# A change to a kernel

A Trainium2 kernel in raw Bass. Each change is traced through the code before it is run; then its result is given, and at the end why.

## The inputs

The reference program's inputs, by name, type and shape:

~~~text
L0_attn_x: float32 [2, 1024, 512]
L0_attn_wq: float32 [512, 512]
L0_attn_bq: float32 [512]
L0_attn_wk: float32 [512, 512]
L0_attn_bk: float32 [512]
L0_attn_wv: float32 [512, 512]
L0_attn_bv: float32 [512]
L0_attn_wo: float32 [512, 512]
L0_attn_bo: float32 [512]
L0_ffn_W_router: float32 [512, 8]
L0_ffn_W_gate: float32 [512, 1376]
L0_ffn_W_up: float32 [512, 1376]
L0_ffn_W_down: float32 [1376, 512]
L0_ffn_sA_gate: float32 [512, 8]
L0_ffn_sB_gate: float32 [8, 1376]
L0_ffn_sA_up: float32 [512, 8]
L0_ffn_sB_up: float32 [8, 1376]
L0_ffn_sA_down: float32 [1376, 8]
L0_ffn_sB_down: float32 [8, 512]
L0_ffn_A_gate: float32 [8, 512, 8]
L0_ffn_B_gate: float32 [8, 8, 1376]
L0_ffn_A_up: float32 [8, 512, 8]
L0_ffn_B_up: float32 [8, 8, 1376]
L0_ffn_A_down: float32 [8, 1376, 8]
L0_ffn_B_down: float32 [8, 8, 512]
L0_ffn_expert_bias: float32 [8]
~~~

## The kernel

This version passes the check below. Parts that the changes do not touch are left out, as marked.

~~~python
import math
from contextlib import ExitStack
import concourse.bass as bass
from concourse import mybir
ALU = mybir.AluOpType
ACT = mybir.ActivationFunctionType
F32 = mybir.dt.float32
F32R = mybir.dt.float32r
P = 128
BATCH, SEQ, D = 2, 1024, 512
TOK = BATCH * SEQ
KD = D // P
TILES = TOK // P
TB = SEQ // P
GT = 4
GN = GT * P
GROUPS = TOK // GN
GB = GROUPS // BATCH
HEADS, DK = 16, 32
HC = P // DK
LO = DK // 2
E, R = 8, 8
TOP_K = 2
ER = E * R
DFF = 1376
FC = -(-DFF // P)
NZ = 2 * ER + 2 * R + E
NV = D + NZ
VA = 3 * P
AUG = DK + 1
UPW = 2 * KD * P
UPB = 2 * 2 * P
UPC = UPW + UPB
DNC = D + ER
DNB = DNC // ER
SHG = P // DK
# ... lines 37 to 44 left out
WQ_PART = {SPLIT_FROM + k: k for k in range(KD)}
WO_PART = {SPLIT_FROM + KD + k: k for k in range(KD)}
# ... lines 47 to 58 stand in the diff
            return ctx.enter_context(nc.semaphore(name))
        def sb(name, shape, dt=F32):
# ... lines 61 to 66 stand in the diff
        kvacc = sb("kvacc", [P, BATCH, KD, AUG])
        kvb = sb("kvb", [P, KD, DK])
        bo_b = sb("bo_b", [P, D])
        bq_c = sb("bq_c", [P, KD])
        nbq = sb("nbq", [P, KD])
        lomask = sb("lomask_sb", [P, 1])
        place = [-(-nc.sbuf_base // 32) * 32]
        def at(name, shape, dt=F32):
            size = 4 * math.prod(shape[1:])
            t = nc.alloc_sbuf_tensor_at(name, shape, dt, offset=place[0])
            place[0] += -(-size // 32) * 32
            assert place[0] <= nc.sbuf_usable_end, (name, place[0])
            return t
# ... lines 80 to 82 left out
        place[0] = up_at + 4 * WO_CHUNK * UPC
# ... lines 84 to 86 left out
        place[0] = up_at + 4 * X3_CHUNK * UPC
        x3a = at("x3a", [P, GT, 2, KD, P], F32R)
        assert place[0] <= up_at + 4 * WQ_CHUNK * UPC
# ... lines 90 to 95 stand in the diff
        m_h = at("m_h", [P, BATCH, KD, D], F32R)
# ... lines 97 to 102 stand in the diff
        assert place[0] == wq_at + 4 * 2 * KD * D
        qexp = at("qexp", [P, 2, GN])
# ... lines 105 to 109 left out
        qf = [qf_even, at("qf_odd", [P, KD, GN])]
        qn_h = at("qn_h", [P, KD, GN], F32R)
        qn_l = at("qn_l", [P, KD, GN], F32R)
        end_at = place[0]
# ... lines 114 to 116 left out
        hcol_at = place[0]
        hcol = at("hcol", [P, KD, DK])
        kcur = at("kcur", [P, BATCH, KD, DK])
        place[0] = m_l_at
        w_raw = at("w_raw", [P, 2, KD, D])
        raw_end = place[0]
        place[0] = end_at
# ... lines 124 to 128 left out
        place[0] = base
# ... lines 130 to 135 left out
        a_raw = at("a_raw", [P, KD, NZ])
# ... lines 137 to 143 stand in the diff
        assert place[0] <= qf_at
        place[0] = qf_at
        kf = at("kf", [P, 2, D])
        vf = at("vf", [P, 2, KD, HC, AUG])
        stage2_at = place[0]
        kvm = at("kvm", [P, BATCH, KD, P])
        place[0] = stage2_at
        xin = at("xin", [P, 2, D])
# ... lines 152 to 160 stand in the diff
        eb_b = at("eb_b", [P, E])
        earlier = at("earlier_sb", [P, E, E])
        zraw = at("zraw", [P, 2, NZ])
        rexp = at("rexp", [P, E])
# ... lines 165 to 167 left out
        gt = at("gt", [P, E, E])
        eq = at("eq", [P, E, E])
# ... lines 170 to 175 stand in the diff
        zt = at("zt", [P, 2 * 2, P], F32R)
        zmask = at("zmask_sb", [P, 1])
        assert place[0] <= hcol_at
        place[0] = zt4_at
        zt4 = zt[:].rearrange("p (a b) n -> p a b n", b=2)
        assert place[0] <= end_at, (place[0], end_at)
        place[0] = base
# ... lines 183 to 191 left out
        place[0] = max(place[0], qf_at)
        silu = at("silu", [P, GN])
        hf = at("hf", [P, GN])
        hid_h = at("hid_h", [P, 2, GN], F32R)
        hid_l = at("hid_l", [P, 2, GN], F32R)
# ... lines 197 to 204 stand in the diff
        bank += [ctx.enter_context(nc.psum_tensor(f"bank{i}", [P, 512], F32)) for i in range(4, 8)]
        ps_kvt, ps_m = bank[7], [[bank[4], bank[5], bank[3], bank[6]], bank[2:6]]
        ps_xt, ps_k, ps_kv, ps_zt = bank[0], bank[1], bank[2], bank[6]
        ps_va, ps_vz = bank[4][:, 0:VA], bank[5][:, 0:P + NZ]
        ps_z = bank[5][:, P:P + NZ]
        ps_q, ps_den, ps_exp, ps_att = [bank[0], bank[1]], bank[2], bank[2:6], [bank[6], bank[7]]
        ps_sh = bank[2:6]
        ps_out, ps_zd, ps_g, ps_u, ps_t = bank[0:4], bank[4], bank[5], bank[6], bank[7]
# ... lines 213 to 219 left out
        dene_done = sem("dene_done")
# ... lines 221 to 226 stand in the diff
        xt_ready = sem("xt_ready")
        xth_done = sem("xth_done")
        xtl_done = sem("xtl_done")
        k_ready = sem("k_ready")
        kb_done = sem("kb_done")
# ... lines 232 to 234 left out
        va_done = sem("va_done")
        vf_done = sem("vf_done")
        vz_ready = sem("vz_ready")
        zraw_done = sem("zraw_done")
        rexp_done = sem("rexp_done")
# ... lines 240 to 245 left out
        scr_xd = [sem("scr_x_even"), sem("scr_x_odd")]
# ... lines 247 to 255 left out
        vare_done = sem("vare_done")
# ... lines 257 to 280 left out
        q_ready = sem("q_ready")
        qrelu_done = sem("qrelu_done")
        qmax_done = sem("qmax_done")
# ... lines 284 to 290 left out
        exp_ready = sem("exp_ready")
        qn_done = sem("qn_done")
        qnh_done = sem("qnh_done")
        qnl_done = sem("qnl_done")
# ... lines 295 to 297 left out
        att_done = sem("att_done")
        att_out = sem("att_out")
# ... lines 300 to 307 left out
        g_ready = sem("g_ready")
        u_ready = sem("u_ready")
        silu_done = sem("silu_done")
        h_done = sem("h_done")
# ... lines 312 to 320 left out
        o_done = sem("o_done")
# ... lines 322 to 324 left out
        def wait(eng, s, value):
            if not isinstance(value, int) or value > 0:
                eng.wait_ge(s, value)
# ... lines 328 to 337 left out
        def ahead(t, n):
            return not isinstance(t, int) or t + n < TILES
        def store_half(eng, h):
            cols = slice(h * D // 2, (h + 1) * D // 2)
            eng.wait_ge(o_done, TILES + h)
            eng.dma_start(out[(TILES - 1) * P:TILES * P, cols], res[:, GT - 1, cols]).then_inc(out_done, 16)
        block = ctx.enter_context(nc.Block())
        @block.sync
# ... lines 346 to 361 stand in the diff
                sp.dma_start(x3a[:, bass.ds(j, 1)].rearrange("p t i k n -> p t (i k n)").bitcast(F32), scr_x[:, bass.ds(j, 1)]
# ... lines 363 to 366 left out
            def store_z(t):
                sp.wait_ge(zt_done, t + 1)
                sp.dma_start(scr_z[:, bass.ds(t, 1)], zt[:].rearrange("p (o k) n -> p o (k n)", o=1).bitcast(F32)
# ... lines 370 to 377 stand in the diff
            def load_up(c, done=up_in):
                sp.dma_start(up_raw[:, bass.ds(c, 1)], dram["ffn_up"][:, bass.ds(c, 1)]).then_inc(done, 16)
            def load_dn(c):
                sp.dma_start(dn_raw[:, bass.ds(c, 1)], dram["ffn_dn"][:, bass.ds(c, 1)]).then_inc(dn_in, 16)
# ... lines 382 to 403 left out
            for t in range(2 * GT + 2, TILES):
# ... lines 405 to 409 left out
                elif t == FC:
                    load_dn(FC - 2)
# ... lines 412 to 421 stand in the diff
                sp.dma_start(x4[:, bass.ds(g % 2, 1)].rearrange("p o t i k n -> p (o t) (i k n)").bitcast(F32),
                             scr_x[:, bass.ds(g * GT, GT)]).then_inc(x4_in, 16)
# ... lines 424 to 447 left out
            sp.wait_ge(q_ready, KD * 2)
# ... lines 449 to 460 stand in the diff
            z4_load(0)
            att_store(GROUPS - 2, True)
# ... lines 463 to 468 stand in the diff
                sp.dma_start(res[:], scr_att[bass.ds(g * GN, GN), :].rearrange("(j p) n -> p j n", p=P)).then_inc(res_in, 16)
            def store(g, js=range(GT)):
                for j in js:
                    sp.wait_ge(o_done, g * GT + j + 1)
# ... lines 473 to 495 left out
        def _(pool):
# ... lines 497 to 499 left out
            nc.gpsimd.memset(zst[:], 0.0)
# ... lines 501 to 511 stand in the diff
                def link(ins):
                    nonlocal done
                    done += 1
# ... lines 515 to 521 stand in the diff
                pool.wait_ge(ahead_done, t + 1)
                link(tt(eq[:], eq[:], earlier[:], ALU.mult))
                link(tt(gt[:], gt[:], eq[:], ALU.add))
                for h in (4, 2):
# ... lines 526 to 532 stand in the diff
                link(tt(ssum[:, 0:1], ssum[:, 0:1], ssum[:, 1:2], ALU.add))
                link(tt(ssum[:, 0:1], ssum[:, 0:1], eps[:], ALU.add))
                link(tt(ssum[:, 0:1], ssum[:, 0:1], lora_rank[:], ALU.mult))
# ... lines 536 to 543 stand in the diff
            pool.dma_start(eb_b[:], dram["ebias"].to_broadcast([P, E])).then_inc(consts_in, 16)
            pool.dma_start(earlier[:].rearrange("p a b -> p (a b)"),
# ... lines 546 to 562 stand in the diff
                    pool.wait_ge(x3r_in[j], 16 * (g + 1))
                    nc.gpsimd.tensor_tensor(x3r[:, j, :], x3r[:, j, :], bo_b[:], ALU.add).then_inc(xbo_done, 1)
# ... lines 565 to 572 left out
            residual(GROUPS - 1)
        @block.scalar
# ... lines 575 to 584 stand in the diff
                pst = ps_zt[:, 0:2 * P].rearrange("p (a n) -> p a n", a=2)
                round_to(zt4[:, :, 1], pst)
                round_to(zt4[0:ER, :, 0], pst[0:ER]).then_inc(zhi_done, 1)
# ... lines 588 to 591 left out
            def stage1(t, half, s):
                first = isinstance(t, int) and t == 0
# ... lines 594 to 598 left out
                wait(act, kf_done, t)
                nc.scalar.activation(kexp[:], krelu[:], ACT.Exp, scale=-1.0).then_inc(kexp_done, 1)
                if first:
                    store_tokens(0, 0)
# ... lines 603 to 628 stand in the diff
            act.wait_ge(a_in, 16)
            for k in range(0, KD, 2):
                round_to(a_h[:, k:k + 2], a_raw[:, k:k + 2]).then_inc(wseth_done, 1)
            tiles(act, stage1)
            def kvt_hi(b):
                act.wait_ge(kvt_ready, b + 1)
                wait(act, m_ready, b * KD)
                round_to(kvt_h[:].rearrange("p k n -> p (k n)"), ps_kvt[:]).then_inc(kvt_h_done, 1)
            def m_hi(b, cs):
                for c in cs:
                    act.wait_ge(m_ready, b * KD + c + 1)
# ... lines 640 to 651 stand in the diff
            def queries(g, cs=range(KD)):
                for c in cs:
                    query_relus(g, c)
                    query_exp(g, c)
# ... lines 656 to 698 left out
            queries(GROUPS - 1, (1, 2, 3))
            act.wait_ge(q_done, GROUPS * KD)
# ... lines 701 to 706 stand in the diff
                round_to(dn_h[:, s], dn_raw[:, bass.ds(c, 1), :].rearrange("p o (b n) -> p (o b) n", n=ER)).then_inc(dnh_done, 1)
            def chunk(n, c, s, first=False, last=False, before=None):
                start = isinstance(n, int) and n == 0
                if not last and not start:
                    split_up(c + 1, 1 - s, n)
                if before is not None:
                    lora_down_hi(before)
# ... lines 714 to 721 stand in the diff
                act.wait_ge(h_done, n + 2)
                round_to(hid_h[:, s, :], hf[:]).then_inc(hidh_done, 1)
# ... lines 724 to 750 left out
        def _(dve):
            def sub(dst, a, b):
# ... lines 753 to 772 stand in the diff
                nc.vector.tensor_tensor(acc, acc, ps_kv[:, 0:KD * AUG], ALU.add).then_inc(kvacc_done, 1)
# ... lines 774 to 788 left out
            def lora_weighted(t, s):
# ... lines 790 to 795 left out
                for a in range(2):
                    last = nc.vector.tensor_tensor(
# ... lines 798 to 806 left out
            def stage1(t, half, s):
# ... lines 808 to 814 stand in the diff
                    tokens_lo(t + 1, 1 - s)
# ... lines 816 to 822 left out
                if s == 0:
                    wait(dve, kv_ready, t)
                nc.vector.scalar_tensor_tensor(kf[:, s, :], kb[:], 0.0, kexp[:], ALU.max, ALU.add).then_inc(kf_done, 1)
# ... lines 826 to 832 stand in the diff
                nc.vector.tensor_copy(zraw[:, s], ps_z).then_inc(zraw_done, 1)
                if first:
                    dve.wait_ge(consts_in, 64)
                    nc.vector.tensor_scalar(nbq[:], bq_c[:], -1.0, None, ALU.mult).then_inc(nbq_done, 1)
# ... lines 837 to 842 left out
                if isinstance(t, int) and t in WO_PART:
                    k = WO_PART[t]
                    dve.wait_ge(woh_done, k + 1)
                    sub(wo_l[:, k], w_raw[:, 0, k], wo_h[:, k]).then_inc(wol_done, 1)
# ... lines 847 to 864 stand in the diff
            dve.sem_inc(kvacc_done, 1)
# ... lines 866 to 879 left out
            def m_lo(b, cs):
# ... lines 881 to 889 stand in the diff
            def attention(g, js, banks=ps_att):
# ... lines 891 to 925 left out
            def scaled(g, cs):
                for c in cs:
                    dve.wait_ge(exp_ready, g * KD + c + 1)
                    nc.vector.tensor_tensor(qf[g % 2][:, c, :], qf[g % 2][:, c, :], ps_exp[c][:], ALU.mult).then_inc(qn_done, 1)
            def normalised_lo(g, cs):
                for c in cs:
                    dve.wait_ge(qn_done, g * KD + c + 1)
                    dve.wait_ge(qnh_done, g * KD + c + 1)
# ... lines 934 to 939 stand in the diff
                if g == 1:
# ... lines 941 to 947 left out
                reciprocal_lo(g)
# ... lines 949 to 984 stand in the diff
            group(2)
            def split_dn(c, s, nth):
# ... lines 987 to 996 stand in the diff
                dve.wait_ge(silu_done, n + 2)
                dve.wait_ge(u_ready, n + 2)
                dve.wait_ge(hidl_done, n + 1)
                nc.vector.tensor_tensor(hf[:], ps_u[:], silu[:], ALU.mult).then_inc(h_done, 1)
                dve.wait_ge(h_done, n + 2)
                dve.wait_ge(hidh_done, n + 2)
                sub(hid_l[:, s, :], hf[:], hid_h[:, s, :]).then_inc(hidl_done, 1)
# ... lines 1004 to 1007 left out
            def lora_down_lo(g):
                dve.wait_ge(zdh_done, 2 * g + 1)
                sub(zd2[ER:2 * ER, :], zw[0:ER, :], zd1[0:ER, :]).then_inc(zdl_done, 1)
            def results(g, halves=False):
# ... lines 1012 to 1038 stand in the diff
            dve.sem_inc(hidl_done, 1)
            attention(GROUPS - 1, range(GT), ps_q)
            dve.wait_ge(att_done, TILES)
# ... lines 1042 to 1048 left out
        def _(pe):
# ... lines 1050 to 1054 left out
            def tile_of(dst, s, wh, wl, split_before=None, upper=None):
                for k in range(KD):
                    if split_before is not None:
                        pe.wait_ge(wsetl_done, split_before + k + 1)
                    if upper is not None and k == 2:
                        pe.wait_ge(wsetl_done, upper)
# ... lines 1061 to 1072 stand in the diff
                if s == 0:
# ... lines 1074 to 1087 left out
            def stage1(t, half, s):
                first = isinstance(t, int) and t == 0
# ... lines 1090 to 1105 stand in the diff
                tile_of(ps_vz, s, va_h[:, :, VA:], va_l[:, :, VA:], upper=2 * KD + 2 if first else None
                        ).then_inc(vz_ready, 1)
# ... lines 1108 to 1111 left out
            def keep_busy(dst, n):
                for _ in range(n):
# ... lines 1114 to 1121 stand in the diff
                wait(pe, kvt_l_done, b)
                for c in range(KD):
# ... lines 1124 to 1131 left out
            def queries(g, cs=range(KD)):
                if 0 in cs:
                    if g == 0:
                        pe.wait_ge(x3a_in, 16 * GT)
                        pe.wait_ge(wql_done, KD)
                    else:
# ... lines 1138 to 1144 stand in the diff
                        last = product(ps_q[c % 2][:], (wq_h[:, k, cols], wq_l[:, k, cols]), rhs,
                                       k == 0, k == KD - 1)
                    last.then_inc(q_ready, 1)
# ... lines 1148 to 1162 left out
            def attention(g, js, banks=ps_att):
                pe.wait_ge(qnl_done, (g + 1) * KD)
                for j in js:
# ... lines 1166 to 1168 left out
                    for c in range(KD):
                        rhs = [m[:, bass.ds(g // GB, 1), c, :].rearrange("p o n -> p (o n)") for m in (m_h, m_l)]
                        cols = slice(j * P, (j + 1) * P)
                        last = product(banks[j % 2][:], (qn_h[:, c, cols], qn_l[:, c, cols]), rhs, c == 0, c == KD - 1)
                    last.then_inc(att_ready, 1)
            def shared_down(g):
                cs = range((g - 1) * SHG, min(g * SHG, FC))
# ... lines 1176 to 1223 left out
            queries(2, (0,))
# ... lines 1225 to 1236 stand in the diff
                    product(dst[:], (up_h[:, s, cols], up_l[:, s, cols]), rhs, k == 0, False)
# ... lines 1238 to 1248 left out
            def down(g, n, s, first=False, last=False, final=False):
# ... lines 1250 to 1260 left out
                for j in range(GT):
                    if final and j == GT - 1:
                        lora_add(g, range(GT - 1))
                    cols = slice(j * P, (j + 1) * P)
# ... lines 1265 to 1308 left out
def kernel(**inputs):
# ... lines 1310 to 1314 left out
    attn = {k.split("_", 2)[2]: np.asarray(v) for k, v in inputs.items() if k.startswith("L0_attn_")}
# ... lines 1316 to 1353 left out
    for c in range(D):
        k, h = c // P, head[c] % HC
        headcol[c % P, k, h] = headcol[c % P, k, LO + h] = 1.0
        headrow[k * DK + h, c % P] = headrow[k * DK + LO + h, c % P] = 1.0
# ... lines 1358 to 1363 stand in the diff
        "bq": attn["bq"].reshape(KD, P).T,
# ... lines 1365 to 1373 left out
    dram, feeds = {}, {}
    for name, shape in INPUTS.items():
        feeds[f"in_{name}"] = np.ascontiguousarray(arrays[name])
        assert feeds[f"in_{name}"].shape == shape
        dram[name] = nc.dram_tensor(f"in_{name}", shape, F32, kind="ExternalInput").ap()
    out = nc.dram_tensor("out_0", (TOK, D), F32, kind="ExternalOutput").ap()
    scr_x = nc.dram_tensor("scr_x", (P, TILES, 2 * KD * P), F32, kind="Internal").ap()
# ... lines 1381 to 1386 stand in the diff
~~~

## The check

Each version is built for the chip and then run in the instruction-level simulator with its race detector on. The run must end, and the outputs must be finite and agree with the reference within bounds. A version can fail by a data race, a semaphore race, a deadlock, NaN or inf, wrong values, a read of memory that it has not written, or a refusal by the build. The simulator fills memory that was never written with NaN and refuses most reads of bytes that still belong to an earlier tile.

## Change 1, to the kernel above

~~~diff
--- before.py
+++ after.py
@@ -47,12 +47,12 @@
 WO_CHUNK, X3_CHUNK, WQ_CHUNK = 2, 5, 8
 ROUTE_STEPS = 10
 INPUTS = {
-    "x": (TOK, D), "wkT": (P, KD, D), "wvT": (P, KD, D), "wqT": (P, KD, D), "woT": (P, KD, D),
+    "x": (TOK, D), "xT": (P, TILES, KD, P), "wkT": (P, KD, D), "wvT": (P, KD, D), "wqT": (P, KD, D), "woT": (P, KD, D),
     "bk": (1, D), "bv": (P, KD, DK), "bo": (1, D), "bq": (P, KD), "a_all": (P, KD, NZ), "ebias": (1, E),
     "ffn_up": (P, FC, UPC), "ffn_dn": (P, FC, DNC), "b_dn": (P, 2, D), "sa_dn": (P, SHN, P), "sb_dn": (P, D),
     "ident": (P, P), "headmask": (P, HC), "headcol": (P, KD, DK), "lomask": (P, 1), "headrow": (P, P), "earlier": (1, E, E), "zmask": (P, 1),
 }
-def program(nc, dram, out, scr_x, scr_z, scr_att, scr_w):
+def program(nc, dram, out, scr_x, scr_z, scr_att, scr_w, scr_r):
     ctx = ExitStack()
     with ctx:
         def sem(name):
@@ -61,6 +61,7 @@
             return ctx.enter_context(nc.sbuf_tensor(name, shape, dt))
         ident = sb("ident_sb", [P, P])
         wtok = sb("wtok", [P, E, TILES])
+        rstd = sb("rstd", [P, TILES])
         bdn = sb("bdn", [P, 2, D], F32R)
         dn_raw = sb("dn_raw", [P, FC, DNC])
         sb_dn = sb("sb_dn_sb", [P, D])
@@ -90,6 +91,7 @@
         place[0] = up_at + 4 * WQ_CHUNK * UPC
         wq_h = at("wq_h", [P, KD, D], F32R)
         wq_l = at("wq_l", [P, KD, D], F32R)
+        rb_even = at("rb_even", [P, GN])
         assert place[0] <= base
         place[0] = base
         x3 = at("x3", [P, GT, 2, KD, P], F32R)
@@ -97,6 +99,8 @@
         wq_at = place[0]
         kvt_h = at("kvt_h", [P, KD, P], F32R)
         kvt_l = at("kvt_l", [P, KD, P], F32R)
+        rb = [rb_even, at("rb_odd", [P, GN])]
+        assert place[0] <= wq_at + 4 * UPC
         place[0] = wq_at + 4 * UPC
         den = at("den", [P, GN])
         qf_even = at("qf_even", [P, KD, GN])
@@ -137,7 +141,6 @@
         xt = at("xt", [P, 2, 2, KD, P], F32R)
         xt_h, xt_l = xt[:, :, 0], xt[:, :, 1]
         bk_b = at("bk_b", [P, D])
-        xn = at("xn", [P, D])
         assert place[0] <= m_l_at
         place[0] = raw_end
         kexp = at("kexp", [P, D])
@@ -152,9 +155,10 @@
         kb = at("kb", [P, D])
         krelu = at("krelu", [P, D])
         stats = at("stats", [P, 6])
-        mv = at("mv", [P, 2])
+        mv = at("mv", [P, 2, 2])
         vare = at("vare", [P, 1])
-        rstd = at("rstd", [P, 1])
+        rs = at("rs", [P, 2])
+        nrs = at("nrs", [P, 2])
         mhalf = at("mhalf", [P, 1])
         epsln, one, minus, eps, lora_rank = (at(n, [P, 1]) for n in ("epsln", "one", "minus", "eps", "lora_rank"))
         spare = at("spare", [P, 1])
@@ -170,6 +174,7 @@
         rank = at("rank", [P, E])
         sel = at("sel", [P, E])
         ssum = at("ssum", [P, 4])
+        xtr = at("xtr", [P, 2, KD, P])
         zt4_at = place[0]
         place[0] = x3r_at + 4 * 2 * D
         zst = at("zst", [P, 2, P])
@@ -197,8 +202,14 @@
         res = at("res", [P, GT, D])
         wexp = at("wexp", [P, GN])
         zw = at("zw", [P, GN])
+        zd_at = place[0]
         zd1 = at("zd1", [P, GN], F32R)
         zd2 = at("zd2", [P, GN], F32R)
+        rb_late = at("rb_late", [P, GROUPS - 1, GN])
+        assert place[0] <= hcol_at
+        place[0] = zd_at
+        assert zd_at == end_at
+        rb_first = at("rb_first", [P, GN])
         bank = [ctx.enter_context(nc.psum_tensor(f"bank{i}", [P, 512], F32)) for i in range(2)]
         pair = ctx.enter_context(nc.psum_tensor("bank23", [P, 2, 512], F32))
         bank += [pair[:, 0, :], pair[:, 1, :]]
@@ -221,6 +232,15 @@
         wseth_done = sem("wseth_done")
         wsetl_done = sem("wsetl_done")
         xin_in = [sem("xin_even"), sem("xin_odd")]
+        xtr_in = [sem("xtr_even"), sem("xtr_odd")]
+        rstd_done = sem("rstd_done")
+        rs_done = sem("rs_done")
+        scr_rd = sem("scr_rd")
+        rb_in = sem("rb_in")
+        rb_first_in = sem("rb_first_in")
+        rb_late_in = sem("rb_late_in")
+        qs_done = sem("qs_done")
+        gs_done = sem("gs_done")
         ln_stats = sem("ln_stats")
         ln_rstd = sem("ln_rstd")
         ln_done = sem("ln_done")
@@ -346,16 +366,25 @@
         def _(sp):
             def load_x(t, s):
                 sp.dma_start(xin[:, s, :], dram["x"][bass.ds(t * P, P), :]).then_inc(xin_in[s], 16)
+            def load_xt(t, s):
+                wait(sp, xtl_done, t - 1)
+                sp.dma_start(xtr[:, s:s + 1].rearrange("p o k n -> p o (k n)"),
+                             dram["xT"][:, bass.ds(t, 1)].rearrange("p o k n -> p o (k n)")).then_inc(xtr_in[s], 16)
+            def load_rb(dst, g, done, n=1):
+                sp.dma_start(dst, scr_r[:, g * GN:(g + n) * GN].to_broadcast([P, n * GN])).then_inc(done, 16)
             load_x(0, 0)
             sp.dma_start(ident[:], dram["ident"]).then_inc(ident_in, 16)
+            load_xt(0, 0)
             load_x(1, 1)
             for k in range(1, KD, 2):
                 sp.dma_start(w_raw[:, 0, k], dram["wkT"][:, k]).then_inc(wk_in[k], 16)
             for k in range(KD):
                 sp.dma_start(w_raw[:, 1, k], dram["wvT"][:, k]).then_inc(wv_in[k], 16)
+            load_xt(1, 1)
             sp.dma_start(a_raw[:], dram["a_all"]).then_inc(a_in, 16)
-            sp.wait_ge(ln_done, 1)
+            sp.wait_ge(ln_stats, 1)
             load_x(2, 0)
+            load_xt(2, 0)
             def x3a_load(j):
                 for s in range(2):
                     sp.wait_ge(scr_xd[s], 16 * (j + 1))
@@ -370,8 +399,9 @@
                              ).then_inc(scr_zd, 16)
             def stage1(t, s, more=True):
                 if more:
-                    sp.wait_ge(ln_done, t + 2)
+                    sp.wait_ge(ln_stats, t + 2)
                     load_x(t + 3, 1 - s)
+                    load_xt(t + 3, 1 - s)
             stage1(0, 0)
             for dst, name in ((hmask, "headmask"), (hcol, "headcol"), (hrow_raw, "headrow"), (lomask, "lomask"), (bv_b, "bv")):
                 sp.dma_start(dst[:], dram[name]).then_inc(s2_in, 16)
@@ -412,10 +442,17 @@
                     load_dn(FC - 1)
                 elif t < FC + 3:
                     load_up(t - FC - 1)
+                if t == TILES - 1:
+                    sp.wait_ge(rstd_done, TILES)
+                    sp.dma_start(scr_r.rearrange("e (t p) -> p (e t)", p=P), rstd[:], allow_slow_non_contiguous=True).then_inc(scr_rd, 16)
+            sp.wait_ge(scr_rd, 16)
+            load_rb(rb[0][:], 0, rb_in)
             sp.wait_ge(k_ready, TILES)
             x3_load(1)
             sp.wait_ge(kf_done, TILES)
             sp.dma_start(sa_dn[:], dram["sa_dn"]).then_inc(sa_in, 16)
+            sp.wait_ge(vz_ready, TILES)
+            load_rb(rb[1][:], 1, rb_in)
             for t in range(TILES - 3, TILES - 1):
                 store_z(t)
             def x4_load(g):
@@ -449,12 +486,16 @@
             for s in range(2):
                 sp.wait_ge(scr_xd[s], 16 * TILES // 2)
             x3_load(2)
+            sp.wait_ge(qs_done, KD)
+            load_rb(rb[0][:], 2, rb_in)
             sp.wait_ge(m_ready, BATCH * KD)
             for c in range(WO_CHUNK, X3_CHUNK):
                 load_up(c)
             att_store(0, True)
             sp.wait_ge(q_ready, KD * 3)
             x3_load(3)
+            sp.wait_ge(qs_done, KD * 2)
+            load_rb(rb[1][:], 3, rb_in)
             att_store(1, True)
             sp.wait_ge(q_ready, KD * GROUPS)
             x4_load(0)
@@ -463,6 +504,8 @@
             for c in range(WQ_CHUNK, FC):
                 load_up(c, up_late_in)
             att_store(GROUPS - 1, False)
+            sp.wait_ge(att_out, 16 * TILES)
+            load_rb(rb_late[:].rearrange("p g n -> p (g n)"), 1, rb_late_in, GROUPS - 1)
             sp.wait_ge(route_done, TILES)
             sp.dma_start(scr_w.rearrange("e (t p) -> p (e t)", p=P), wtok[:].rearrange("p e t -> p (e t)"), allow_slow_non_contiguous=True).then_inc(scr_wd, 16)
             def res_load(g):
@@ -501,11 +544,14 @@
             nc.gpsimd.memset(vf[:, :, :, :, DK:AUG], 1.0)
             nc.gpsimd.memset(mhalf[:], -0.5).then_inc(vare_done, 1)
             pool.wait_ge(vare_done, 1)
-            def rstd_of(t):
+            def rstd_of(t, s):
                 pool.wait_ge(ln_stats, t + 1)
-                nc.gpsimd.tensor_tensor(vare[:], mv[:, 1:2], epsln[:], ALU.add).then_inc(vare_done, 1)
+                nc.gpsimd.tensor_tensor(vare[:], mv[:, s, 1:2], epsln[:], ALU.add).then_inc(vare_done, 1)
                 pool.wait_ge(vare_done, t + 2)
-                nc.gpsimd.tensor_tensor(rstd[:], vare[:], mhalf[:], ALU.pow).then_inc(ln_rstd, 1)
+                nc.gpsimd.tensor_tensor(rs[:, s:s + 1], vare[:], mhalf[:], ALU.pow).then_inc(rs_done, 1)
+                pool.wait_ge(rs_done, t + 1)
+                nc.gpsimd.tensor_tensor(nrs[:, s:s + 1], rs[:, s:s + 1], minus[:], ALU.mult).then_inc(ln_rstd, 1)
+                nc.gpsimd.tensor_tensor(rstd[:, bass.ds(t, 1)], rs[:, s:s + 1], one[:], ALU.mult).then_inc(rstd_done, 1)
             tt = nc.gpsimd.tensor_tensor
             def links(t):
                 done = 0
@@ -515,7 +561,7 @@
                     ins.then_inc(route_step, 1)
                     pool.wait_ge(route_step, t * ROUTE_STEPS + done)
                 return link
-            def route(t, more=True):
+            def route(t, s, more=True):
                 link = links(t)
                 pool.wait_ge(rexp_done, t + 1)
                 tt(rden1[:], rexp[:], one[:].to_broadcast([P, E]), ALU.add).then_inc(rden1_done, 1)
@@ -526,7 +572,7 @@
                     link(tt(gt[:, :, 0:h], gt[:, :, 0:h], gt[:, :, h:2 * h], ALU.add))
                 tt(rank[:], gt[:, :, 0], gt[:, :, 1], ALU.add).then_inc(rank_done, 1)
                 if more:
-                    rstd_of(t + 3)
+                    rstd_of(t + 2, s)
                 pool.wait_ge(sel_done, t + 1)
                 link(tt(ssum[:, 0:4], sel[:, 0:4], sel[:, 4:8], ALU.add))
                 link(tt(ssum[:, 0:2], ssum[:, 0:2], ssum[:, 2:4], ALU.add))
@@ -536,8 +582,8 @@
                 link(tt(ssum[:, 0:1], ssum[:, 0:1], minus[:], ALU.pow))
                 tt(wtok[:, :, bass.ds(t, 1)].rearrange("p e o -> p (e o)"), sel[:], ssum[:, 0:1].to_broadcast([P, E]),
                    ALU.mult).then_inc(route_done, 1)
-            rstd_of(0)
-            rstd_of(1)
+            rstd_of(0, 0)
+            rstd_of(1, 1)
             pool.wait_ge(wk_in[KD - 1], 16)
             pool.dma_start(bk_b[:], dram["bk"].to_broadcast([P, D])).then_inc(bk_in, 16)
             pool.wait_ge(wv_in[1], 16)
@@ -546,17 +592,16 @@
                            dram["earlier"].rearrange("o a b -> o (a b)").to_broadcast([P, E * E])).then_inc(consts_in, 16)
             pool.dma_start(bq_c[:], dram["bq"]).then_inc(consts_in, 16)
             pool.dma_start(zmask[:], dram["zmask"]).then_inc(consts_in, 16)
-            rstd_of(2)
-            with pool.Fori(0, TILES - 3) as t:
-                route(t)
-            route(TILES - 3, more=False)
+            with pool.Fori(0, TILES // 2 - 1) as p:
+                route(2 * p, 0)
+                route(2 * p + 1, 1)
             def key_sums(b):
                 pool.wait_ge(kvacc_done, (b + 1) * TB // 2 + 1)
                 tt(kcur[:, b], hcol[:], kvacc[:, b, :, DK:AUG].to_broadcast([P, KD, DK]), ALU.mult).then_inc(kcur_done, 1)
             pool.wait_ge(s2_in, 16 * STAGE2_LOADS)
             key_sums(0)
-            route(TILES - 2, more=False)
-            route(TILES - 1, more=False)
+            route(TILES - 2, 0, more=False)
+            route(TILES - 1, 1, more=False)
             key_sums(1)
             def residual(g):
                 for j in range(GT):
@@ -575,10 +620,12 @@
         def _(act):
             def round_to(dst, src):
                 return nc.scalar.activation(dst, src, ACT.Copy)
+            def values_of(dst, src, s):
+                return nc.scalar.activation(dst, src, ACT.Copy, scale=rs[:, s:s + 1])
             def tokens_hi(t, s, uses):
-                act.wait_ge(xt_ready, t + 1)
+                act.wait_ge(ln_done, t + 1)
                 wait(act, scr_xd[s], 16 * uses)
-                round_to(xt_h[:, s].rearrange("p k n -> p (k n)"), ps_xt[:]).then_inc(xth_done, 1)
+                round_to(xt_h[:, s], xtr[:, s]).then_inc(xth_done, 1)
             def lora_out(t):
                 act.wait_ge(zt_ready, t + 1)
                 act.wait_ge(scr_zd, 16 * (t + 1))
@@ -603,26 +650,26 @@
                 if ahead(t, 1):
                     store_tokens(t + 1, 1 - s)
                 act.wait_ge(va_ready, t + 1)
-                round_to(vf[:, s, 0:KD - 1, :, 0:DK], ps_va.rearrange("p (k h n) -> p k h n", h=HC, n=DK)).then_inc(va_done, 1)
+                act.wait_ge(ln_rstd, t + 1)
+                values_of(vf[:, s, 0:KD - 1, :, 0:DK], ps_va.rearrange("p (k h n) -> p k h n", h=HC, n=DK), s).then_inc(va_done, 1)
                 if isinstance(t, int) and t in WQ_PART:
                     act.wait_ge(s2_in, 16 * STAGE2_LOADS)
                     round_to(wq_h[:, WQ_PART[t]], w_raw[:, 1, WQ_PART[t]]).then_inc(wqh_done, 1)
                 if isinstance(t, int) and t in WO_PART:
                     round_to(wo_h[:, WO_PART[t]], w_raw[:, 0, WO_PART[t]]).then_inc(woh_done, 1)
                 act.wait_ge(zraw_done, t + 1)
-                round_to(vf[:, s, KD - 1, :, 0:DK], ps_vz[:, 0:P].rearrange("p (h n) -> p h n", n=DK)).then_inc(vf_done, 1)
-                nc.scalar.activation(rexp[:], zraw[:, s, NZ - E:], ACT.Exp, scale=-1.0).then_inc(rexp_done, 1)
+                values_of(vf[:, s, KD - 1, :, 0:DK], ps_vz[:, 0:P].rearrange("p (h n) -> p h n", n=DK), s).then_inc(vf_done, 1)
+                nc.scalar.activation(rexp[:], zraw[:, s, NZ - E:], ACT.Exp, scale=nrs[:, s:s + 1]).then_inc(rexp_done, 1)
                 if behind(t, 2):
                     lora_out(t - 2)
             act.wait_ge(vare_done, 1)
             for k in range(0, KD, 2):
                 act.dma_start(w_raw[:, 0, k], dram["wkT"][:, k]).then_inc(wk_in[k], 16)
             act.sem_inc(scr_zd, 16)
+            tokens_hi(0, 0, 0)
             for k in range(KD):
                 act.wait_ge(wk_in[k], 16)
                 round_to(wk_h[:, k], w_raw[:, 0, k]).then_inc(wseth_done, 1)
-                if k == 0:
-                    tokens_hi(0, 0, 0)
             for k in range(KD):
                 act.wait_ge(wv_in[k], 16)
                 round_to(wv_h[:, k], w_raw[:, 1, k]).then_inc(wseth_done, 1)
@@ -640,12 +687,11 @@
                     round_to(m_h[:, b, c], ps_m[b][c][:]).then_inc(m_h_done, 1)
             def query_relus(g, c):
                 n = g * KD + c
-                act.wait_ge(q_ready, n + 1)
+                act.wait_ge(qs_done, n + 1)
                 wait(act, q_done, n - 1)
-                nc.scalar.activation(qexp[:, c % 2, :], ps_q[c % 2][:], ACT.Relu, scale=-1.0,
-                                     bias=nbq[:, c:c + 1]).then_inc(qrelu_done, 1)
-                nc.scalar.activation(qf[g % 2][:, c, :], ps_q[c % 2][:], ACT.Relu, bias=bq_c[:, c:c + 1]
-                                     ).then_inc(qmax_done, 1)
+                q = qf[g % 2][:, c, :]
+                nc.scalar.activation(qexp[:, c % 2, :], q, ACT.Relu, scale=-1.0, bias=nbq[:, c:c + 1]).then_inc(qrelu_done, 1)
+                nc.scalar.activation(q, q, ACT.Relu, bias=bq_c[:, c:c + 1]).then_inc(qmax_done, 1)
             def query_exp(g, c):
                 act.wait_ge(qrelu_done, g * KD + c + 1)
                 nc.scalar.activation(qexp[:, c % 2, :], qexp[:, c % 2, :], ACT.Exp, scale=-1.0).then_inc(qexp_done, 1)
@@ -701,6 +747,8 @@
             act.wait_ge(up_in, 16 * WQ_CHUNK)
             split_up(0, 0, 0)
             normalised(GROUPS - 1, more=False)
+            act.wait_ge(exp_ready, KD * GROUPS)
+            act.dma_start(rb_first[:], scr_r[:, 0:GN].to_broadcast([P, GN])).then_inc(rb_first_in, 16)
             split_up(1, 1, 0)
             def split_dn(c, s, through):
                 act.wait_ge(d_done, through + 1)
@@ -714,8 +762,8 @@
                 if not start:
                     split_dn(c, s, n if first else n - 1)
                     act.wait_ge(h_done, n + 1)
-                act.wait_ge(g_ready, n + 1)
-                nc.scalar.activation(silu[:], ps_g[:], ACT.Silu).then_inc(silu_done, 1)
+                act.wait_ge(gs_done, n + 1)
+                nc.scalar.activation(silu[:], silu[:], ACT.Silu).then_inc(silu_done, 1)
                 if start:
                     act.wait_ge(att_done, TILES)
                     split_dn(c, s, 0)
@@ -753,20 +801,19 @@
                 return nc.vector.tensor_tensor(dst, a, b.bitcast(F32), ALU.subtract)
             def stats_of(t, s, uses):
                 dve.wait_ge(xin_in[s], 16 * (uses + 1))
+                wait(dve, ln_stats, t)
                 nc.vector.bn_stats(stats[:], xin[:, s, :]).then_inc(bn_done, 1)
                 dve.wait_ge(bn_done, t + 1)
-                wait(dve, ln_done, t)
                 nc.vector.memset(spare[:], 0.0)
-                nc.vector.bn_aggr(mv[:], stats[:]).then_inc(ln_stats, 1)
-            def normalise(t, s):
-                dve.wait_ge(ln_rstd, t + 1)
-                wait(dve, xt_ready, t)
-                nc.vector.tensor_scalar(xn[:], xin[:, s, :], mv[:, 0:1], rstd[:], ALU.subtract, ALU.mult
-                                        ).then_inc(ln_done, 1)
+                nc.vector.bn_aggr(mv[:, s], stats[:]).then_inc(ln_stats, 1)
+            def centre(t, s, uses):
+                dve.wait_ge(xt_ready, t + 1)
+                dve.wait_ge(xtr_in[s], 16 * (uses + 1))
+                nc.vector.tensor_tensor(xtr[:, s], xtr[:, s], ps_xt[:, s * P:(s + 1) * P].unsqueeze(1).to_broadcast([P, KD, P]),
+                                        ALU.subtract).then_inc(ln_done, 1)
             def tokens_lo(t, s):
                 dve.wait_ge(xth_done, t + 1)
-                sub(xt_l[:, s].rearrange("p k n -> p (k n)"), ps_xt[:], xt_h[:, s].rearrange("p k n -> p (k n)")
-                    ).then_inc(xtl_done, 1)
+                sub(xt_l[:, s], xtr[:, s], xt_h[:, s]).then_inc(xtl_done, 1)
             def key_values(t, pair):
                 dve.wait_ge(kv_ready, t + 1)
                 acc = kvacc[:, bass.ds(pair // (TB // 2), 1)].rearrange("p o k n -> p (o k n)")
@@ -808,7 +855,8 @@
                 first = isinstance(t, int) and t == 0
                 dve.wait_ge(k_ready, t + 1)
                 wait(dve, kf_done, t)
-                nc.vector.tensor_tensor(kb[:], ps_k[:], bk_b[:], ALU.add).then_inc(kb_done, 1)
+                dve.wait_ge(ln_rstd, t + 1)
+                nc.vector.scalar_tensor_tensor(kb[:], ps_k[:], rs[:, s:s + 1], bk_b[:], ALU.mult, ALU.add).then_inc(kb_done, 1)
                 if not first:
                     compare(t - 1)
                 if ahead(t, 1):
@@ -826,7 +874,7 @@
                 if isinstance(t, int) and t == TILES - 2:
                     heads_of(0)
                 if ahead(t, 2):
-                    normalise(t + 2, s)
+                    centre(t + 2, s, half + 1)
                 dve.wait_ge(vz_ready, t + 1)
                 if behind(t, 2):
                     dve.wait_ge(zst_done, t - 1)
@@ -847,18 +895,17 @@
                 if behind(t, 2):
                     lora_lo(t - 2)
             stats_of(0, 0, 0)
-            normalise(0, 0)
             stats_of(1, 1, 0)
+            centre(0, 0, 0)
+            tokens_lo(0, 0)
             for k in range(KD):
                 dve.wait_ge(wseth_done, k + 1)
                 sub(wk_l[:, k], w_raw[:, 0, k], wk_h[:, k]).then_inc(wsetl_done, 1)
-                if k == 0:
-                    tokens_lo(0, 0)
             for k in range(KD):
                 dve.wait_ge(wseth_done, KD + k + 1)
                 sub(wv_l[:, k], w_raw[:, 1, k], wv_h[:, k]).then_inc(wsetl_done, 1)
                 if k == KD - 1:
-                    normalise(1, 1)
+                    centre(1, 1, 0)
             for k in range(0, KD, 2):
                 dve.wait_ge(wseth_done, 2 * KD + k // 2 + 1)
                 sub(a_l[:, k:k + 2], a_raw[:, k:k + 2], a_h[:, k:k + 2]).then_inc(wsetl_done, 1)
@@ -881,9 +928,17 @@
                 for c in cs:
                     dve.wait_ge(m_h_done, b * KD + c + 1)
                     sub(m_l[:, b, c], ps_m[b][c][:], m_h[:, b, c]).then_inc(m_l_done, 1)
+            def query_scaled(g, c):
+                dve.wait_ge(q_ready, g * KD + c + 1)
+                dve.wait_ge(rb_in, 16 * (g + 1))
+                if g > 1:
+                    dve.wait_ge(qnl_done, (g - 1) * KD)
+                nc.vector.tensor_tensor(qf[g % 2][:, c, :], ps_q[c % 2][:], rb[g % 2][:], ALU.mult).then_inc(qs_done, 1)
             def queries(g, cs=range(KD)):
                 for c in cs:
                     n = g * KD + c
+                    if c + 1 in cs:
+                        query_scaled(g, c + 1)
                     dve.wait_ge(qmax_done, n + 1)
                     dve.wait_ge(qexp_done, n + 1)
                     nc.vector.tensor_tensor(qf[g % 2][:, c, :], qf[g % 2][:, c, :], qexp[:, c % 2, :], ALU.add).then_inc(q_done, 1)
@@ -934,6 +989,7 @@
                     sub(qn_l[:, c, :], qf[g % 2][:, c, :], qn_h[:, c, :]).then_inc(qnl_done, 1)
             def group(g, last=False):
                 if g > 1:
+                    query_scaled(g, 1)
                     queries(g, (1, 2, 3))
                     shared_down(g, FC - (GROUPS - 2) * SHG if last else SHG)
                 attention(g - 1, (0,))
@@ -949,36 +1005,48 @@
                 attention(g - 1, (2, 3))
                 scaled(g, (0, 1, 2))
                 if not last:
+                    query_scaled(g + 1, 0)
+                scaled(g, (3,))
+                if not last:
                     queries(g + 1, (0,))
-                scaled(g, (3,))
                 if last:
                     normalised_lo(g, (2, 3))
             compare(TILES - 1)
             kvt_lo(0)
             lora_weighted(TILES - 2, TILES % 2)
             select(TILES - 1)
-            queries(0, (0,))
+            for par in range(2):
+                dve.wait_ge(scr_xd[par], 16 * TILES // 2)
+            query_scaled(0, 0)
             key_values(TILES - 1, TILES // 2 - 1)
             heads_of(1)
-            queries(0, (1,))
+            queries(0, (0,))
+            query_scaled(0, 1)
             lora_weighted(TILES - 1, (TILES - 1) % 2)
             lora_lo(TILES - 2)
-            queries(0, (2,))
+            queries(0, (1,))
+            query_scaled(0, 2)
             dve.wait_ge(bdnh_done, 1)
             sub(bdn[0:ER, 1], bdn_raw[0:ER, 1], bdn[0:ER, 1]).then_inc(bdn_done, 1)
+            queries(0, (2,))
+            query_scaled(0, 3)
             queries(0, (3,))
             m_lo(0, (0, 1))
             reciprocals(0)
+            query_scaled(1, 0)
             m_lo(0, (2, 3))
             dve.wait_ge(bdn_done, 1)
             reciprocal_lo(0)
+            queries(1, (0,))
+            query_scaled(1, 1)
             scaled(0, (0, 1))
-            queries(1, (0,))
+            queries(1, (1,))
             scaled(0, (2, 3))
-            queries(1, (1,))
+            query_scaled(1, 2)
             kvt_lo(1)
             lora_lo(TILES - 1)
             queries(1, (2,))
+            query_scaled(1, 3)
             m_lo(1, range(KD))
             queries(1, (3,))
             group(1)
@@ -987,10 +1055,21 @@
                 dve.wait_ge(dnh_done, nth)
                 sub(dn_l[:, s], dn_raw[:, bass.ds(c, 1), :].rearrange("p o (b n) -> p (o b) n", n=ER), dn_h[:, s]
                     ).then_inc(dnl_done, 1)
-            def chunk(n, c, s, last=False, due=None):
+            def gate_scaled(n, g):
+                dve.wait_ge(g_ready, n + 1)
+                if isinstance(g, int) and g == 0:
+                    dve.wait_ge(rb_first_in, 16)
+                    dve.wait_ge(silu_done, 1)
+                    r = rb_first[:]
+                else:
+                    dve.wait_ge(rb_late_in, 16)
+                    r = rb_late[:, bass.ds(g - 1, 1)].rearrange("p o n -> p (o n)")
+                nc.vector.tensor_tensor(silu[:], ps_g[:], r, ALU.mult).then_inc(gs_done, 1)
+            def chunk(n, c, s, g, last=False, due=None):
                 start = isinstance(n, int) and n == 0
                 if not last and not start:
                     split_up(c + 1, 1 - s, n + 2)
+                gate_scaled(n, g)
                 split_dn(c, s, n + 1)
                 if due is not None:
                     due()
@@ -1012,27 +1091,28 @@
                 dve.wait_ge(res_in, 16 * (g + 1))
                 for j in range(GT):
                     dve.wait_ge(o_ready, g * GT + j + 1)
+                    r = rstd[:, bass.ds(g * GT + j, 1)]
                     if halves and j == GT - 1:
                         for h in range(2):
                             cols = slice(h * D // 2, (h + 1) * D // 2)
-                            nc.vector.tensor_tensor(res[:, j, cols], res[:, j, cols], ps_out[j][:, cols], ALU.add
-                                                    ).then_inc(o_done, 1)
+                            nc.vector.scalar_tensor_tensor(res[:, j, cols], ps_out[j][:, cols], r, res[:, j, cols], ALU.mult, ALU.add
+                                                           ).then_inc(o_done, 1)
                     else:
-                        nc.vector.tensor_tensor(res[:, j, :], res[:, j, :], ps_out[j][:], ALU.add).then_inc(o_done, 1)
+                        nc.vector.scalar_tensor_tensor(res[:, j, :], ps_out[j][:], r, res[:, j, :], ALU.mult, ALU.add).then_inc(o_done, 1)
             def late_group(g, before=None):
                 n = g * FC
                 if before is not None:
                     split_up(0, 0, n + 1)
                 if before is not None:
                     lora_down_weighted(before)
-                chunk(n, 0, 0, due=None if before is None else lambda: lora_down_lo(before))
+                chunk(n, 0, 0, g, due=None if before is None else lambda: lora_down_lo(before))
                 if before is None:
                     dve.wait_ge(att_out, 16 * TILES)
-                chunk(n + 1, 1, 1, due=None if before is None else lambda: results(before))
+                chunk(n + 1, 1, 1, g, due=None if before is None else lambda: results(before))
                 with dve.Fori(0, (FC - 3) // 2) as i:
-                    chunk(n + 2 * i + 2, 2 * i + 2, 0)
-                    chunk(n + 2 * i + 3, 2 * i + 3, 1)
-                chunk(n + FC - 1, FC - 1, 0, last=True)
+                    chunk(n + 2 * i + 2, 2 * i + 2, 0, g)
+                    chunk(n + 2 * i + 3, 2 * i + 3, 1, g)
+                chunk(n + FC - 1, FC - 1, 0, g, last=True)
             group(GROUPS - 1, last=True)
             split_up(1, 1, 2)
             dve.sem_inc(h_done, 1)
@@ -1061,12 +1141,11 @@
                     last = product(dst, (xt_h[:, s, k, :], xt_l[:, s, k, :]), (wh[:, k, :], wl[:, k, :]),
                                    k == 0, k == KD - 1)
                 return last
-            def transpose_tokens(t):
-                pe.wait_ge(ln_done, t + 1)
-                wait(pe, xtl_done, t)
-                for k in range(KD):
-                    last = nc.tensor.transpose(ps_xt[:, k * P:(k + 1) * P], xn[:, k * P:(k + 1) * P], ident[:])
-                last.then_inc(xt_ready, 1)
+            def mean_rows(t, s):
+                pe.wait_ge(ln_stats, t + 1)
+                wait(pe, ln_done, t - 1)
+                nc.tensor.transpose(ps_xt[:, s * P:(s + 1) * P], mv[:, s, 0:1].to_broadcast([P, P]), ident[:]
+                                    ).then_inc(xt_ready, 1)
             def keys_by_values(t, pair, s):
                 pe.wait_ge(kf_done, t + 1)
                 pe.wait_ge(vf_done, t + 1)
@@ -1090,16 +1169,16 @@
                 pe.wait_ge(xtl_done, t + 1)
                 wait(pe, kb_done, t)
                 tile_of(ps_k[:], s, wk_h, wk_l, split_before=0 if first else None).then_inc(k_ready, 1)
-                if ahead(t, 1) and not first:
-                    transpose_tokens(t + 1)
+                if first:
+                    mean_rows(1, 1)
                 if s == 0 and behind(t, 2):
                     keys_by_values(t - 2, half - 1, 0)
                     keys_by_values(t - 1, half - 1, 1)
                 wait(pe, va_done, t)
                 tile_of(ps_va, s, va_h[:, :, 0:VA], va_l[:, :, 0:VA], split_before=KD if first else None
                         ).then_inc(va_ready, 1)
-                if first:
-                    transpose_tokens(1)
+                if ahead(t, 2):
+                    mean_rows(t + 2, s)
                 wait(pe, vf_done, t)
                 if first:
                     pe.wait_ge(wsetl_done, 2 * KD + 1)
@@ -1114,8 +1193,8 @@
                     nc.tensor.matmul(dst[:, 0:P], ident[:], ident[:], start=True, stop=True)
             pe.wait_ge(ident_in, 16)
             keep_busy(ps_t, 5)
-            transpose_tokens(0)
-            keep_busy(ps_t, 4)
+            mean_rows(0, 0)
+            keep_busy(ps_t, 8)
             tiles(pe, stage1)
             def kv_transposed(b):
                 pe.wait_ge(kvm_done, b + 1)
@@ -1138,7 +1217,7 @@
                         pe.wait_ge(x3_in, 16 * g)
                 x = x3 if g else x3a
                 for c in cs:
-                    wait(pe, qmax_done, g * KD + c - 1)
+                    wait(pe, qs_done, g * KD + c - 1)
                     for k in range(KD):
                         cols = slice(c * P, (c + 1) * P)
                         rhs = (x[:, :, 0, k, :], x[:, :, 1, k, :])
@@ -1225,12 +1304,12 @@
             group3(2)
             def gate_or_up(g, n, s, a, first=False):
                 pe.wait_ge(upl_done, n + 1)
-                dst, free, ready = ((ps_g, silu_done, g_ready), (ps_u, h_done, u_ready))[a]
+                dst, free, ready, uses = ((ps_g, gs_done, g_ready, n), (ps_u, h_done, u_ready, n + 1))[a]
                 if isinstance(n, int) and n == 0:
-                    free, n = ((qn_done, GROUPS * KD - 1), (att_done, TILES - GT - 2))[a]
+                    free, uses = ((qn_done, GROUPS * KD), (att_done, TILES - GT - 1))[a]
                 if first:
                     pe.wait_ge(x4_in, 16 * (g + 1))
-                pe.wait_ge(free, n + 1)
+                pe.wait_ge(free, uses)
                 for k in range(KD):
                     cols = slice((a * KD + k) * P, (a * KD + k + 1) * P)
                     rhs = [x4[:, bass.ds(g % 2, 1), :, i, k, :].rearrange("p o t n -> p (o t) n") for i in range(2)]
@@ -1358,6 +1437,7 @@
     lomask[np.arange(P) % DK >= LO] = -1.0
     arrays = {
         "x": attn["x"].reshape(TOK, D),
+        "xT": attn["x"].reshape(TILES, P, KD, P).transpose(3, 0, 2, 1),
         "wkT": chunked(attn["wk"].T), "wvT": chunked(attn["wv"].T),
         "wqT": chunked(attn["wq"].T), "woT": chunked(attn["wo"].T),
         "bk": attn["bk"].reshape(1, D), "bv": np.repeat(attn["bv"].reshape(KD, HC, 1, DK), DK, axis=2).reshape(KD, P, DK).transpose(1, 0, 2), "bo": attn["bo"].reshape(1, D),
@@ -1381,6 +1461,7 @@
     scr_z = nc.dram_tensor("scr_z", (P, TILES, 4 * P), F32, kind="Internal").ap()
     scr_att = nc.dram_tensor("scr_att", (TOK, D), F32, kind="Internal").ap()
     scr_w = nc.dram_tensor("scr_w", (E, TOK), F32, kind="Internal").ap()
-    program(nc, dram, out, scr_x, scr_z, scr_att, scr_w)
+    scr_r = nc.dram_tensor("scr_r", (1, TOK), F32, kind="Internal").ap()
+    program(nc, dram, out, scr_x, scr_z, scr_att, scr_w, scr_r)
     r = run_bass_kernel_spmd(nc, [feeds], core_ids=[0])
     return r.results[0]["out_0"].reshape(BATCH, SEQ, D)
~~~

### Trace

1. Hunks in order.
- `INPUTS` gains `xT`; `program` gains `scr_r`, a DRAM row of 2048 values.
- SBUF: `rstd` becomes [P, TILES]; `rb_even`, `rb_odd`, `rb_late`, `rb_first`, `xtr`, `rs` and `nrs` are new; `mv` gets two slots; `xn` goes.
- Semaphores: `xtr_in` (two), `rstd_done`, `rs_done`, `scr_rd`, `rb_in`, `rb_first_in`, `rb_late_in`, `qs_done`, `gs_done`.
- SP: `load_xt`, `load_rb`; token loads now wait on `ln_stats`; `rstd` is stored to `scr_r`.
- Pool: `rstd_of(t, s)` writes `rs`, `nrs` and `rstd`; the route loop is unrolled by two.
- ACT: values and rexp are scaled by `rs`/`nrs`; query relus read `qf`; Silu runs in place.
- DVE: `centre`, `query_scaled`, `gate_scaled`, scaled `kb`, scaled results.
- PE: `mean_rows` into `ps_xt` (bank 0); freeing waits move to `qs_done` and `gs_done`.

2. Arithmetic. Tokens are only centred, so each use needs the factor r. Keys get it in `kb`, values in `values_of`, the router in `scale=nrs`, queries in `query_scaled`, the gate in `gate_scaled`. The up product stays unscaled and `results` multiplies by `rstd`, which also covers the linear LoRA path. No factor is missing in the printed lines; the body of `compare` is left out.

3. Exact spaces. UPC = 1024 + 512 = 1536, so a chunk is 6144 B. Chunks 8 to 10 give 18432 B; `wq_h` + `wq_l` + `rb_even` = 8192 + 8192 + 2048 = 18432 B. `kvt_h` + `kvt_l` + `rb_odd` = 3 × 2048 = 6144 B = `4 * UPC`. Both fit to the byte, provided that `base` closes the up area, whose line is not printed.

4. Could `mv[:, s]` be overwritten early? `stats_of(t+2)` must follow PE's read and Pool's read of tile t. DVE's `centre(t)` waited `xt_ready` t+1, and `kb` in `stage1(t)` waited `ln_rstd` t+1. The exact place of the `stats_of` call is left out, but a place after `kb` closes it.

5. Could bank 0 collide? `mean_rows(t+2, s)` writes one column block while `centre(t+1)` may read another, and the Trainium skill's PSUM page makes any columns of one bank and quadrant collide. The printed wait `wait(pe, ln_done, t - 1)` covers only the centre two tiles back. `pe.wait_ge(ln_stats, t + 1)` adds more: for tile 2 it asks for `ln_stats` 3, which DVE raises in `stage1(0)`, behind `centre(1, 1, 0)` in its strict FIFO. For tile 1, PE has already waited `xtl_done` 1, behind `centre(0)`. Middle trip t = 6: `mean_rows(8)` needs `ln_stats` 9, from `stage1(6)`, and `centre(7)` stands in `stage1(5)`. Ordered.

6. `xtr` reuse: `load_xt(t)` waits `xtl_done` t-1, that is `tokens_lo(t-2)`, which follows the ACT read. For t = 2 the wait is 1, and `tokens_lo(0)` needs `ident`, `xin`, `xtr_in[0]` and ACT's `tokens_hi(0, 0, 0)`, all issued earlier. No stall. The parity semaphores keep one load in flight per semaphore.

7. `rs` reuse: `rstd_of(t+2, s)` comes after `rexp_done` t+1 in `route(t)`. Rexp is ACT's last reader of slot s for tile t and itself waits `zraw_done`, behind DVE's `kb`. The loop runs p = 0..6, so `route(13)` makes tile 15 and `rstd_done` reaches 16. `vare_done` is 1 + t + 1 at its wait, as written. `kb(t+2)` needs `route(t)` up to its rank, which needs `compare(t)` from DVE `stage1(t+1)`: earlier, so no cycle.

8. Now `rb_in`, one semaphore for four loads.
   - SP: `load_rb(rb[0][:], 0, rb_in)` after `scr_rd`; then waits on `k_ready`, `kf_done` and `vz_ready` at TILES; then `load_rb(rb[1][:], 1, rb_in)`.
   - DVE: `dve.wait_ge(rb_in, 16 * (g + 1))`, so 16 for group 0.

   Does anything make load 1 wait for load 0 to land? The three waits are raised by PE and DVE stage-1 work, and the only printed reader of `rb_in` is `query_scaled`, first called as `query_scaled(0, 0)` after the stage-1 loop. None of those counts depends on `rb_in`. SP itself never waits on `rb_in`.

   So both DMAs may be in flight at once. Each adds 16 as up to 16 engines finish separately. The value 16 can be reached with, say, 10 from load 0 and 6 from load 1. The Trainium skill's DMA page says completion is not FIFO per issuing engine and warns that two DMAs in flight on one semaphore can pass such a wait early; it asks for one semaphore per slot.

9. Could the distance in time close it? Load 0 is issued around tile 15 and load 1 at the end of that tile, so in practice load 0 may well have landed. That is timing, not an ordering edge. The kernel elsewhere keeps separate counters for exactly this: `wk_in[k]`, `wv_in[k]`, `xin_in` even and odd, `up_late_in` beside `up_in`; the visible shared ones (`up_in`, `consts_in`, `s2_in`) are awaited at their totals.

10. Load 2: `sp.wait_ge(qs_done, KD)` is group 0's work, which needed only 16. Load 1 may still be unfinished when load 2 starts, so the group 1 wait at 32 can also be met by different increments. Load 3 waits `qs_done` 8, which passed the wait at 32, but that wait is already ambiguous.

11. Remaining places. The `gs_done` / `silu_done` chain: PE waits `gs_done` n before gate n, DVE scales, ACT squares up with Silu in place behind `gs_done` n+1. DVE's next write of `silu` at n+1 follows its own multiply for `h_done`, which waited on Silu. `rb_late` is a single DMA on its own semaphore. For up chunks over `rb_even`, `q_ready` 16 implies `qs_done` 14, past group 2's reads at 12.

12. Weighing: the arithmetic, the slots and the bank hold as far as printed. The fault is that `rb_in` counts two unordered DMAs while DVE waits at a partial count. A detector that checks which increments can meet a wait should report it at the first `query_scaled`, whatever the data turns out to be. The forecast is a semaphore race.

Verdict before the run: it fails with a semaphore race (chance of passing: 20 in 100).

### Result

The version failed with a semaphore race.

~~~text
SemaphoreRace: DVE (I-2059) waits for semaphore $123 rb_in >= 16, which can be met by SP (I-308) (incremented it to 16) and also by SP (I-314) (incremented it to 32): on hardware the wait may pass after either.
~~~

## Trying a fix

Step 8 already found this fault. I-308 and I-314, the increments to 16 and 32, are the loads of `rb[0]` and `rb[1]`; I-2059 is the wait in `query_scaled` for group 0. Step 10's later loads need the same cure: a semaphore per buffer, counted within its own parity.

~~~diff
--- before.py
+++ after.py
@@ -237,5 +237,5 @@
         rs_done = sem("rs_done")
         scr_rd = sem("scr_rd")
-        rb_in = sem("rb_in")
+        rb_in = [sem("rb_in_even"), sem("rb_in_odd")]
         rb_first_in = sem("rb_first_in")
         rb_late_in = sem("rb_late_in")
@@ -447,5 +447,5 @@
                     sp.dma_start(scr_r.rearrange("e (t p) -> p (e t)", p=P), rstd[:], allow_slow_non_contiguous=True).then_inc(scr_rd, 16)
             sp.wait_ge(scr_rd, 16)
-            load_rb(rb[0][:], 0, rb_in)
+            load_rb(rb[0][:], 0, rb_in[0])
             sp.wait_ge(k_ready, TILES)
             x3_load(1)
@@ -453,5 +453,5 @@
             sp.dma_start(sa_dn[:], dram["sa_dn"]).then_inc(sa_in, 16)
             sp.wait_ge(vz_ready, TILES)
-            load_rb(rb[1][:], 1, rb_in)
+            load_rb(rb[1][:], 1, rb_in[1])
             for t in range(TILES - 3, TILES - 1):
                 store_z(t)
@@ -488,5 +488,5 @@
             x3_load(2)
             sp.wait_ge(qs_done, KD)
-            load_rb(rb[0][:], 2, rb_in)
+            load_rb(rb[0][:], 2, rb_in[0])
             sp.wait_ge(m_ready, BATCH * KD)
             for c in range(WO_CHUNK, X3_CHUNK):
@@ -496,5 +496,5 @@
             x3_load(3)
             sp.wait_ge(qs_done, KD * 2)
-            load_rb(rb[1][:], 3, rb_in)
+            load_rb(rb[1][:], 3, rb_in[1])
             att_store(1, True)
             sp.wait_ge(q_ready, KD * GROUPS)
@@ -931,5 +931,5 @@
             def query_scaled(g, c):
                 dve.wait_ge(q_ready, g * KD + c + 1)
-                dve.wait_ge(rb_in, 16 * (g + 1))
+                dve.wait_ge(rb_in[g % 2], 16 * (g // 2 + 1))
                 if g > 1:
                     dve.wait_ge(qnl_done, (g - 1) * KD)
~~~

Groups 0 and 1 now wait for 16 on separate semaphores. Load 2 follows `qs_done` 4 and load 3 follows `qs_done` 8, so each second increment comes after the first wait on its semaphore; groups 2 and 3 wait for 32. No transfer or buffer moves, and one semaphore is added. The remaining risk is a second fault hidden by this report, such as an unprinted reader of memory that `rb_late` or `rb_first` reuses. Chance of passing: 77 in 100.

The patched version passed the check.

The run confirms that the two semaphores remove the reported race and that no hidden fault then shows in the check; the patched version was not run on a chip. The patch cures the fault: every load and wait stays in place, no order is added, and it costs one semaphore. The try is wrong that the later loads need the same cure: in change 1 loads 2 and 3 were already ordered, as told below, and their hunks only carry them over to the split semaphores. No further printed `rb_in` use needs mending.

## Why change 1 failed

The deciding rule: for a wait for at least a count, an increment that it does not count but that could stand in for a counted one is safe only when ordered after the wait or after the increments that it counts. The Trainium skill's DMA page gives the ground: engines finish a DMA independently. Before the change no row factors were loaded; ACT read the query banks directly. On a chip DVE could multiply by `rb[0]` before all of it landed; the gap in time may make that rare (not run).

The trace in hindsight. The forecast was right, and step 8 decided it. Step 10 is false: it misses the SP wait `sp.wait_ge(q_ready, KD * 2)`, which stands before load 2. PE's last query product of group 1 waits for `qs_done` 6, which DVE raises in `query_scaled(1, 1)`, behind its wait for `rb_in` at 32. Only loads 0 and 1 have been issued by then, so both have landed, and load 2 is ordered after the increments that the group 1 waits count. In the same way `sp.wait_ge(q_ready, KD * 3)` puts load 3 behind `qs_done` 10 and so behind the wait at 48. Only loads 0 and 1 race. Recounted: 18432 B, 6144 B, `qs_done` 4 and 8, `rstd_done` 16, and query 16 implying `qs_done` 14 all hold.

One remark in step 9 is too broad: `x4_in` and `res_in` are visible shared counters too, and both are awaited at the partial count `16 * (g + 1)`. The forecast does not rest on that remark.

Step 3 rested on an unprinted `base`, step 4 on the unprinted place of the `stats_of` call, and step 2 left `compare` open. The patched version keeps those lines, so its pass clears them for the check, and the bank 0 order of step 5 too, but not for a chip.

To carry over. When a change loads two buffers through one DMA semaphore and waits at a partial count, check that some wait proves the first load landed before the second is issued; waits on other engines' progress do not count unless they depend on that load.
